# A change to a kernel

A Trainium2 kernel in raw Bass. Each change is traced through the code before it is run; then its result is given, and at the end why.

## The inputs

From the reference program:

~~~python
kernel_name = 'mk_gps_d1_gnn_r8_853ba5'
~~~

The reference program's inputs, by name, type and shape:

~~~text
x: float32 [12500, 256]
src: int32 [200000]
dst: int32 [200000]
L0_gnn_w1: float32 [256, 256]
L0_gnn_b1: float32 [256]
L0_gnn_gamma: float32 [256]
L0_gnn_beta: float32 [256]
L0_gnn_w2: float32 [256, 256]
L0_gnn_b2: float32 [256]
L0_gnn_w_gcn: float32 [256, 256]
L0_gnn_b_gcn: float32 [256]
L0_mix_wq: float32 [256, 256]
L0_mix_bq: float32 [256]
L0_mix_wk: float32 [256, 256]
L0_mix_bk: float32 [256]
L0_mix_wv: float32 [256, 256]
L0_mix_bv: float32 [256]
L0_mix_wo: float32 [256, 256]
L0_mix_bo: float32 [256]
L0_ffn_W_gat: float32 [256, 16]
L0_ffn_att_src: float32 [4, 4]
L0_ffn_att_dst: float32 [4, 4]
L0_ffn_b_gat: float32 [16]
L0_ffn_ln_gamma: float32 [16]
L0_ffn_ln_beta: float32 [16]
L0_ffn_W1: float32 [4, 256, 512]
L0_ffn_b1: float32 [4, 512]
L0_ffn_W2: float32 [4, 512, 256]
L0_ffn_b2: float32 [4, 256]
L0_ffn_edge_index: int32 [2, 131072]
~~~

## The kernel

This version passes the check below. Parts that the changes do not touch are left out, as marked.

~~~python
from contextlib import ExitStack, nullcontext
import concourse.bass as bass
from concourse import mybir
F32 = mybir.dt.float32
I32 = mybir.dt.int32
U32 = mybir.dt.uint32
U16 = mybir.dt.uint16
BF16 = mybir.dt.bfloat16
ALU = mybir.AluOpType
ACT = mybir.ActivationFunctionType
AX = mybir.AxisListType
N = 12500
D = 256
P = 128
TN = 125
NT = N // TN
SUB = 4
BN = SUB * TN
NB = N // BN
# ... lines 20 to 22 left out
E_GCN, GCN_P = 200000, 125
# ... lines 24 to 31 left out
UNIT_GCN = 1
S_GCN = steps_for(E_GCN, UNIT_GCN)
G_GCN = -(-S_GCN // P)
NE, FF = 4, 512
# ... lines 36 to 38 left out
GW = GH * NE
ROW = GW + GH
TROW = ROW + GH
SELF = 1 << 14
HALF = E_GAT // P
GC = -(-(E_GAT + N) // P)
# ... lines 45 to 50 stand in the diff
        body(i * 2 + 1, i, 1)
    if NB % 2:
        body(NB - 1, NB // 2, 0)
class Mem:
# ... lines 55 to 67 left out
    def sb(self, name, shape, dt=F32):
        return self.ctx.enter_context(self.nc.sbuf_tensor(name, shape, dt))
    def ps(self, name, shape, dt=F32):
        return self.ctx.enter_context(self.nc.psum_tensor(name, shape, dt))
    def sem(self, name):
        self.sems.append(self.nc.alloc_semaphore(name))
        return self.sems[-1]
    def gather_sem(self, name):
        self.kept.append(self.nc.alloc_semaphore(name))
        return self.kept[-1]
    def dram(self, name, shape, dt=F32):
        return self.nc.dram_tensor(name, shape, dt).ap()
def constants(nc, m, K):
    K.ident = m.sb("ident", [P, P])
    K.ones = m.sb("ones", [P, P])
    K.before = m.sb("before", [P, P])
    K.iota = m.sb("iota", [P, P])
    K.iota_h = m.sb("iota_h", [P, P], BF16)
    K.head = m.sb("head", [P, P])
    K.part = m.sb("part", [P, 1])
# ... lines 88 to 90 left out
    with nc.Block() as block:
        @block.gpsimd
        def _(pool):
            pool.memset(K.ident[:], 0.0).then_inc(q_s, 1)
            pool.memset(K.ones[:], 1.0).then_inc(q_s, 1)
            pool.memset(K.before[:], 0.0).then_inc(q_s, 1)
            pool.iota(iota_i[:], [[1, P]], base=0, channel_multiplier=0).then_inc(q_s, 1)
            pool.iota(part_i[:], [[1, 1]], base=0, channel_multiplier=1).then_inc(q_s, 1)
# ... lines 99 to 111 left out
        def _(dve):
            dve.wait_ge(q_s, 5)
            dve.tensor_copy(K.iota[:], iota_i[:]).then_inc(v_s, 1)
            dve.tensor_copy(K.iota_h[:], iota_i[:]).then_inc(v_s, 1)
# ... lines 116 to 122 left out
def places(nc, K, tag, n_part, cols, tile_h, cnt_all, base, place, unsorted=None):
    with ExitStack() as ctx:
# ... lines 125 to 137 left out
        with nc.Block() as block:
            @block.vector
            def _(dve):
                with where(dve, unsorted):
# ... lines 142 to 156 left out
                    def mark(t, e):
                        dve.tensor_scalar(eq[q, e], tile_h[q], K.iota[q, bass.ds(t, 1)], None,
                                          ALU.is_equal).then_inc(marked, 1)
# ... lines 160 to 198 left out
class Scatter:
    def __init__(self, m, tag, pairs, n_part, place, pay):
        self.pairs, self.q, self.place, self.pay = pairs, slice(0, n_part), place, pay
        self.at = m.sb(tag + "_at", [P, HALVES, BATCH], U32)
# ... lines 203 to 205 left out
    def run(self, pool, first, rounds):
        q = self.q
        def one(i, h):
            c = (i + first) * (BATCH * HALVES) + h * BATCH
            pool.tensor_copy(self.at[q, h], self.place[q, bass.ds(c, BATCH)]).then_inc(self.staged, 1)
# ... lines 211 to 233 left out
def load_edges(nc, m, K, A):
    K.unsorted = m.sb("unsorted", [1, 1], I32)
    K.gcn_pay = m.sb("gcn_pay", [P, GCN_C, 2], I32)
    K.gcn_tile = m.sb("gcn_tile", [P, GCN_C], BF16)
    K.gcn_node = m.sb("gcn_node", [P, GCN_C], BF16)
    with ExitStack() as ctx:
# ... lines 240 to 244 left out
        after = m.sb("after", [P, 1], I32)
# ... lines 246 to 252 left out
        with nc.Block() as block:
# ... lines 254 to 276 left out
            def _(dve):
# ... lines 278 to 286 left out
                done(dve.tensor_copy(K.gcn_tile[0:c], ti[0:c]))
                done(dve.scalar_tensor_tensor(K.gcn_node[0:c], ti[0:c], -float(TN), raw[0:c, 1], ALU.mult, ALU.add))
# ... lines 289 to 300 left out
def first_half(nc, K, A):
    HB = 16
    rounds = GCN_C // HB
    each = rounds // NB
    c = GCN_P
    with ExitStack() as ctx:
        m = Mem(nc, ctx)
        w1T = m.sb("w1T", [P, KC, D])
        w2 = m.sb("w2", [P, KC, D])
        wgT = m.sb("wgT", [P, KC, D])
# ... lines 311 to 319 stand in the diff
        st6 = m.sb("a_st6", [P, 2, SUB, 6])
# ... lines 321 to 328 stand in the diff
        pb = m.ps("a_pb", [P, 512])
        (w_s, both_s, numbered, node_s, tile_s, used, st_s, mv_s, eps_s, root_s, rec_s, xn_s, turned, xnT_s, h_s, hT_s,
         stat_s, deg_s, v) = (m.sem("a_" + s) for s in (
             "w", "both", "numbered", "node", "tile", "used", "st", "mv", "eps", "root", "rec", "xn", "turned", "xnT",
             "h", "hT", "stat", "deg", "v"))
        x_in = [m.sem(f"a_x_in{s}") for s in range(3)]
        stored = [m.sem(f"a_stored{s}") for s in range(2)]
        q = slice(0, TN)
        def hT(k):
            return K.acc[:].rearrange("p (k j) f -> p k (j f)", j=SUB)[:, k, 0:KC * BN].rearrange("p (c n) -> p c n", c=KC)
        with nc.Block() as block:
            @block.sync
            def _(sp):
# ... lines 342 to 348 left out
                with nc.allow_non_contiguous_dma(reason="biases"):
                    for t, a in ((b1c, A.b1), (b2c, A.b2)):
# ... lines 351 to 361 left out
            def _(pe):
                def degrees(r):
# ... lines 364 to 370 stand in the diff
                    pe.wait_ge(xn_s, (k + 1) * SUB)
                    if k:
                        pe.wait_ge(xnT_s, k * KC)
                    for ch in range(KC):
                        for j in range(SUB):
                            mm = pe.transpose(ptr[:, ch, j * TN:(j + 1) * TN], xn[q, k % 2, j, ch * P:(ch + 1) * P],
                                              K.ident[q, q])
# ... lines 378 to 400 left out
                mm.then_inc(both_s, 1)
                pe.wait_ge(numbered, 1 + KC)
# ... lines 403 to 409 stand in the diff
                def root(k):
                    act.wait_ge(eps_s, k + 1)
# ... lines 412 to 414 left out
                for k in range(NB):
# ... lines 416 to 421 left out
                        act.wait_ge(turned, k * KC + ch + 1)
                        act.copy(xnT[:, k % 2, ch], ptr[:, ch, 0:BN]).then_inc(xnT_s, 1)
# ... lines 424 to 440 stand in the diff
                    for j in range(SUB):
                        dve.bn_stats(st6[q, s, j], xin[q, k % 3, j]).then_inc(st_s, 1)
# ... lines 443 to 461 left out
                dve.tensor_copy(number, K.iota_h[:, 0:TN].unsqueeze(2).to_broadcast([P, TN, HB])).then_inc(numbered, 1)
# ... lines 463 to 478 left out
                dve.wait_ge(w_s, 16 * 5)
# ... lines 480 to 488 stand in the diff
                dve.wait_ge(both_s, 2)
# ... lines 490 to 496 stand in the diff
def table_rows(nc, K, A):
    with ExitStack() as ctx:
# ... lines 499 to 504 left out
        px = m.ps("r_px", [P, 2, SUB, D])
# ... lines 506 to 508 left out
        q = slice(0, TN)
        G = G_GCN
        wide = P * UNIT_GCN
# ... lines 512 to 525 left out
        cols = m.sb("t_cols", [P, 2, 2, P])
        ptr = m.ps("t_ptr", [P, 2, 4, P])
        t_s, split, turned, used, tile_s = (m.sem("t_" + s) for s in ("v", "split", "turned", "used", "tile"))
        fetched = m.gather_sem("t_fetched")
        TABLE = 16 + G
        at = [4 + g for g in range(G)]
        def hT(k):
            return K.acc[:].rearrange("p (k j) f -> p k (j f)", j=SUB)[:, k, 0:KC * BN].rearrange("p (c n) -> p c n", c=KC)
        with nc.Block() as block:
            @block.sync
            def _(sp):
# ... lines 537 to 539 left out
                for k in range(NB):
                    if k == 1:
                        sp.wait_ge(t_s, TABLE)
                        with nc.allow_non_contiguous_dma(reason="a small table"):
                            sp.dma_start(K.gcn_td.rearrange("(g p) -> p g", p=P), tile_i[:]).then_inc(tile_s, 16)
                    if k == 3:
                        sp.wait_ge(tile_s, 16)
                        sp.dma_start(K.gcn_tiles[:], K.gcn_td.rearrange("(a s) -> a s", a=1)).then_inc(tile_s, 16)
# ... lines 548 to 551 left out
                sp.wait_ge(tile_s, 32)
# ... lines 553 to 583 left out
            def _(act):
# ... lines 585 to 593 left out
                def rows(k):
# ... lines 595 to 604 left out
            def _(dve):
# ... lines 606 to 647 left out
                def split_up(g):
# ... lines 649 to 652 left out
                    dve.tensor_copy(cols[:, s, 0], pair[:, g, :, 0]).then_inc(split, 1)
                    dve.tensor_scalar(cols[:, s, 1], pair[:, g, :, 1], node0[:, g:g + 1], None, ALU.subtract).then_inc(split, 1)
# ... lines 655 to 658 left out
                for k in range(NB):
                    for a in range(2):
                        two = slice(2 * a, 2 * a + 2)
# ... lines 662 to 664 left out
                        dve.tensor_tensor(tmp[q, k % 2, two], px[q, k % 2, two],
                                          K.b_both[q].unsqueeze(1).to_broadcast([TN, 2, D]), ALU.add).then_inc(tmp_s, 1)
                    if k + 1 in at:
                        split_up(at.index(k + 1))
                    if k - 1 in at:
                        take(at.index(k - 1))
# ... lines 671 to 674 left out
SLOTS = S_GCN // 2
def gather_mix(nc, K, A):
    RING, HB = 4, 16
# ... lines 678 to 684 stand in the diff
        area = m.sb("m_area", [P, 9148])
        def part(at, size, shape=None, **kw):
            view = area[:, at:at + size]
            return view.rearrange(shape, **kw) if shape else view
# ... lines 689 to 708 left out
        tile_i = part(1024, 1024).bitcast(I32)
        tile_h = part(2048, 512).bitcast(BF16)
# ... lines 711 to 717 stand in the diff
        heads = m.sb("m_heads", [P, KC, P])
        rn = m.sb("m_rn", [P, 2, SUB, 8])
        cnt2, upto, ends, tot = (m.sb("m_" + s, [P, NT]) for s in ("cnt2", "upto", "ends", "tot"))
        pa = m.ps("m_pa", [P, 512])
        pb = m.ps("m_pb", [P, 512])
        pc = m.ps("m_pc", [P, 512])
# ... lines 724 to 727 left out
        (raw_s, id_s, node_s, tile_s, used, last_s, lastp) = (m.sem("d_" + s) for s in (
            "raw", "id", "node", "tile", "used", "last", "lastp"))
        in_n, out_q, in_q, in_x, out_x = ([m.sem(f"m_{x}{s}") for s in range(2)] for x in (
            "in_n", "out_q", "in_q", "in_x", "out_x"))
        half = GAT_C // HB
        X = [K.so_x[:, b] for b in range(2)]
        raw = X[1].bitcast(I32).rearrange("p (a c) -> p a c", a=2)
        loops = X[0][:, HALF:2 * HALF].bitcast(I32)
        own = K.so_own[:]
# ... lines 737 to 739 left out
        pt = m.ps("so_pt", [P, 4, P])
        loaded, made, v, turned, copied, listed, back, sign_s = (m.sem("so_" + x) for x in (
            "loaded", "made", "v", "turned", "copied", "listed", "back", "sign"))
        q = slice(0, TN)
# ... lines 744 to 752 left out
        K.goes, K.opens, K.cut = (flat[:, 4 * HALF - (i + 1) * GC:4 * HALF - i * GC] for i in range(3))
        K.gat_src = own[:, 0:GC].bitcast(U32)
        with nc.Block() as block:
            @block.gpsimd
            def _(pool):
                pool.iota(loops, [[-1, HALF]], base=E_GAT - 1, channel_multiplier=-HALF).then_inc(made, 1)
                pool.iota(odd[:], [[1, 1]], base=0, channel_multiplier=1).then_inc(made, 1)
                for g in range(S_GCN // 4):
                    if g >= RING:
                        pool.wait_ge(mm_s, 2 * (g - RING + 1))
                    for j in range(4):
                        pool.indirect_dma_start(out=rows[:, g % RING, j], out_offset=None, in_=K.table,
                                                in_offset=bass.IndirectOffsetOnAxis(
                                                    ap=K.gcn_srcT[:, 4 * g + j:4 * g + j + 1], axis=0)
                                                ).then_inc(got[g % RING], 16)
            @block.sync
            def _(sp):
# ... lines 770 to 773 left out
                sp.dma_start(bv, A.bv.rearrange("(a c o) -> a c o", a=1, c=KC).to_broadcast([P, KC, P])).then_inc(w_s, 16)
# ... lines 775 to 818 left out
            def _(pe):
                def gathered(p):
                    g, j = divmod(p, 2)
                    if j == 0:
                        pe.wait_ge(hot_s, g + 1)
                        pe.wait_ge(got[g % RING], 64 * (g // RING + 1))
# ... lines 825 to 831 stand in the diff
                    n = k * KC + o
                    if o == 0:
# ... lines 834 to 837 left out
                    for c in range(KC):
                        mm = pe.matmul(pa[:, 0:BN], wq[:, c, o * P:(o + 1) * P], xnT[:, k % 2, c], start=c == 0, stop=c == KC - 1)
# ... lines 840 to 858 left out
                def middle(i):
                    if i == 4:
                        pe.wait_ge(mid_s, 9)
                        for c in range(KC):
                            pe.transpose(pa[:, c * P:(c + 1) * P], kvm[:, c], K.ident[:])
# ... lines 864 to 872 left out
                def second(k, r):
# ... lines 874 to 884 left out
                    if r == 2:
                        pe.wait_ge(r_s, 2 * (k + 1))
                        for j in range(SUB):
                            mm = pe.transpose(pa[0:8, j * TN:(j + 1) * TN], rn[q, s, j], K.ident[q, q])
                        mm.then_inc(rT_s, 1)
                    if r in (3, 4):
                        c = r - 3
                        pe.wait_ge(rc_s, k + 1)
                        pe.matmul((pb, pa)[c][:, 0:BN], heads[0:8, c], rnT[0:8], start=True, stop=True).then_inc(b_s, 1)
# ... lines 894 to 903 left out
                def degrees(i):
                    r, b0 = divmod(4 * i, HB)
                    if b0 == 0:
# ... lines 907 to 913 stand in the diff
                def turner():
                    def turn(src, h):
                        if h[0]:
                            pe.wait_ge(copied, h[0])
                        for g in range(4):
                            mm = pe.transpose(pt[:, g], src[:, (h[1] * 4 + g) * P:(h[1] * 4 + g + 1) * P], K.ident[:])
# ... lines 920 to 955 left out
                order = turner()
                for p in range(SLOTS):
                    gathered(p)
                    k, r = divmod(p - MIX1, W1)
                    if 0 <= k < NB:
                        if r in (0, 2):
                            project_q(k, r // 2)
                        elif r in (3, 5, 7, 9):
                            project_kv(k, (r - 3) // 2)
                        elif r in (6, 8, 10, 12):
# ... lines 966 to 971 left out
                        degrees(p - HIST - W3)
# ... lines 973 to 978 stand in the diff
            def _(act):
                def q_parts(k, o):
# ... lines 981 to 985 left out
                    act.activation(qe[:, o], pa[:, 0:BN], ACT.Relu, bias=bq[:, 1, o:o + 1], scale=-1.0).then_inc(qe_s, 1)
                    if k >= 2:
                        act.wait_ge(out_q[k % 2], 16 * (k // 2))
                    act.activation(qf[:, k % 2, o], pa[:, 0:BN], ACT.Relu, bias=bq[:, 0, o:o + 1]).then_inc(qr_s, 1)
# ... lines 990 to 1002 left out
                def second(k):
# ... lines 1004 to 1006 left out
                    act.copy(rnT[0:8], pa[0:8, 0:BN]).then_inc(rc_s, 1)
# ... lines 1008 to 1053 left out
                order = copier()
                for p in range(SLOTS):
                    k, r = divmod(p - MIX1, W1)
                    if 0 <= k < NB:
                        if r in (0, 2):
                            q_parts(k, r // 2)
                        elif r in (3, 5, 7, 9):
# ... lines 1061 to 1064 left out
                    if p % 2 == 0:
                        next(order, None)
# ... lines 1067 to 1081 stand in the diff
                        if p or b:
                            dve.wait_ge(add_s, 2 * p + b)
                        dve.tensor_tensor(a, a, ps[q, p % 4, b], ALU.add).then_inc(add_s, 1)
# ... lines 1085 to 1092 left out
                def middle(i):
# ... lines 1094 to 1100 left out
                    if i == 2:
# ... lines 1102 to 1107 left out
                        dve.tensor_tensor(zc[:], mask[:], kvs[:, :, P:P + 1].to_broadcast([P, KC, 8]), ALU.mult).then_inc(mid_s, 1)
                    if i == 5:
                        dve.wait_ge(midp_s, 1)
                        dve.tensor_copy(kvT.rearrange("p c e -> p (c e)"), pa[:, 0:KC * P]).then_inc(mid_s, 1)
                        dve.tensor_copy(heads[0:8].rearrange("p c e -> p (c e)"), pb[0:8, 0:KC * P]).then_inc(mid_s, 1)
                    if i == 7:
                        dve.wait_ge(midp_s, 2)
                        dve.tensor_copy(kvw.rearrange("p c o -> p (c o)"), pa[:]).then_inc(mid_s, 1)
                def second(k, r):
# ... lines 1117 to 1125 left out
                    if r in (4, 5):
# ... lines 1127 to 1130 left out
                        dve.tensor_tensor(qs[:, c], qT[:, s, c], (pb, pa)[c][:, 0:BN], ALU.mult).then_inc(qs_s, 1)
# ... lines 1132 to 1137 left out
                        dve.tensor_tensor(two, two, (pb, pc)[a][q].rearrange("p (j f) -> p j f", j=2), ALU.add).then_inc(x_s, 1)
                def degrees(i):
# ... lines 1140 to 1151 stand in the diff
                        dve.tensor_scalar(tile_i, raw_d, 1.0 / TN, 0.5 / TN - 0.5, ALU.mult, ALU.add).then_inc(id_s, 1)
                        dve.wait_ge(id_s, 1)
                    if i == 1:
                        dve.tensor_copy(tile_h, tile_i).then_inc(id_s, 1)
                        dve.scalar_tensor_tensor(node_h, tile_i, -float(TN), raw_d, ALU.mult, ALU.add).then_inc(id_s, 1)
                    if i == 2:
                        dve.tensor_copy(number[:], K.iota_h[:, q].unsqueeze(2).to_broadcast([P, TN, HB])).then_inc(id_s, 1)
# ... lines 1159 to 1242 left out
                def lists():
# ... lines 1244 to 1271 left out
                    then(dve.tensor_scalar(K.opens, K.goes, -1.0, 1.0, ALU.mult, ALU.add))
                    yield
# ... lines 1274 to 1288 stand in the diff
                            q_sum(k, r // 2)
                        elif r in (4, 6, 8, 10):
# ... lines 1291 to 1298 left out
                    if p % 2 == 0:
                        next(order, None)
# ... lines 1301 to 1320 stand in the diff
    with ExitStack() as ctx:
# ... lines 1322 to 1334 left out
        ptr = m.ps("c_ptr", [P, 2, KC, 512])
        ph = m.ps("c_ph", [P, 2, 512])
        S = {n: m.sem("c_" + n) for n in (
            "w", "x1", "st", "mv", "eps", "root", "rec", "xf", "turned", "xfT", "h", "h_sb", "prod", "row", "trow", "out", "pass")}
# ... lines 1339 to 1341 left out
        with nc.Block() as block:
            @block.sync
            def _(sp):
                sp.dma_start(wg[:], A.W_gat.rearrange("(c p) o -> p c o", p=P)).then_inc(S["w"], 16)
                for n, a in enumerate((A.att_src, A.att_dst)):
                    sp.dma_start(att[:, n], a.rearrange("(o h) e -> o (h e)", o=1).to_broadcast([P, GW])
# ... lines 1348 to 1378 left out
            def _(dve):
# ... lines 1380 to 1417 left out
                shape = [TN, NT, GW]
# ... lines 1419 to 1467 left out
        self.b2 = m.sb("f_b2", [P, NE, D])
# ... lines 1469 to 1480 left out
def gat_experts(nc, K, A):
    W = 102
    chunks = GC // W
    at_block = [3, 5, 8, 10, 12, 15, 17, 19]
    with ExitStack() as ctx:
        m = Mem(nc, ctx)
        X = K.expert
        rows = m.sb("n_rows", [P, 3, W, TROW])
# ... lines 1489 to 1501 left out
        py = m.ps("p_py", [P, 2, 2, 512])
        head_s, v, exp_s, max_s, eaten, zeroed = (m.sem("n_" + s) for s in ("head", "v", "exp", "max", "eaten", "zeroed"))
        w_s, up_s, hh_s, down_s, xb_s, ob_s = (m.sem("p_" + s) for s in ("w", "up", "hh", "down", "xb", "ob"))
# ... lines 1505 to 1511 left out
        with nc.Block() as block:
# ... lines 1513 to 1526 left out
            def _(sp):
# ... lines 1528 to 1540 left out
                for e in range(NE):
                    sp.dma_start(X.w1[:, e], A.W1[e].rearrange("(c p) o -> p c o", p=P)).then_inc(w_s, 16)
                    sp.dma_start(X.w2[:, e], A.W2[e].rearrange("(c p) o -> p c o", p=P)).then_inc(w_s, 16)
                    sp.dma_start(X.b2[:, e], A.b2f[e:e + 1].to_broadcast([P, D])).then_inc(w_s, 16)
# ... lines 1545 to 1559 left out
                for s in range(2):
                    sp.wait_ge(stored[s], 16 * ((chunks + 1 - s) // 2))
                    sp.wait_ge(kept[s], 32 * ((EARLY + 1 - s) // 2))
                sp.wait_ge(zeroed, 17)
            @block.tensor
            def _(pe):
# ... lines 1566 to 1572 left out
                def down(k, e):
# ... lines 1574 to 1576 left out
                    for j in range(SUB):
                        X.down(pe, py, e, j).then_inc(down_s, 1)
# ... lines 1579 to 1586 left out
            def _(dve):
# ... lines 1588 to 1635 left out
                def take(k, e):
# ... lines 1637 to 1646 left out
                    for a in range(2):
                        pair = slice(2 * a, 2 * a + 2)
                        dve.wait_ge(down_s, (k * NE + e) * SUB + 2 * a + 2)
# ... lines 1650 to 1670 left out
            def _(act):
                def gelu(k, e):
                    if k or e >= 2:
                        act.wait_ge(down_s, (k * NE + e - 1) * SUB)
                    for o in range(MC):
                        act.wait_ge(up_s, k * (NE * MC) + e * MC + o + 1)
                        act.activation(X.hh[:, e % 2, o], ph[:, o, 0:BN], ACT.Gelu, bias=X.b1[:, e, o:o + 1]).then_inc(hh_s, 1)
# ... lines 1678 to 1692 left out
def gat_finish(nc, K):
    with ExitStack() as ctx:
# ... lines 1695 to 1704 left out
        part = m.sb("f_part", [P, 2, ROW])
# ... lines 1706 to 1710 left out
        with nc.Block() as block:
# ... lines 1712 to 1726 left out
            def _(pe):
# ... lines 1728 to 1732 left out
                pe.transpose(pb[:, 1], mx[r, 0:P], K.ident[r, r]).then_inc(turned, 1)
# ... lines 1734 to 1740 left out
            def _(dve):
# ... lines 1742 to 1766 left out
                for a, t in enumerate((carry[:, 0], row[:, 0:ROW])):
                    step(dve.tensor_tensor(part[:, a, 0:GW].rearrange("p (h e) -> p h e", h=GH),
                                           t[:, 0:GW].rearrange("p (h e) -> p h e", h=GH),
                                           two[:, a].unsqueeze(2).to_broadcast([P, GH, NE]), ALU.mult), wait=False)
                    step(dve.tensor_tensor(part[:, a, GW:ROW], t[:, GW:ROW], two[:, a], ALU.mult), wait=a == 1)
# ... lines 1772 to 1782 stand in the diff
        X = K.expert
        row = m.sb("e_row", [P, 3, GW])
# ... lines 1785 to 1791 left out
        ob = m.sb("z_ob", [P, RING, SUB, NE, D])
        part = m.sb("z_part", [P, RING, SUB, D])
        y = m.sb("z_y", [P, 2, SUB, D])
        ph = m.ps("z_ph", [P, MC, 512])
        py = m.ps("z_py", [P, 2, 2, 512])
        row_s, v, root, ex = (m.sem("e_" + s) for s in ("row", "v", "root", "exp"))
        gated, up_s, hh_s, down_s, y_s, part_s, sum_s = (m.sem("z_" + s) for s in (
            "gated", "up", "hh", "down", "y", "part", "sum"))
        in_o = [m.sem(f"z_in_o{s}") for s in range(RING)]
        out_o = [m.sem(f"z_out_o{s}") for s in range(RING)]
        in_x = [m.sem(f"z_in_x{s}") for s in range(2)]
        in_y = [m.sem(f"z_in_y{s}") for s in range(2)]
        out_y = [m.sem(f"z_out_y{s}") for s in range(2)]
        q = slice(0, TN)
        NY, NO = NE * SUB * 2, (NE - 1) * SUB
        with nc.Block() as block:
            @block.sync
            def _(sp):
                def out_rows(k):
                    return A.out[k * BN:(k + 1) * BN].rearrange("(j p) f -> p j f", p=TN)
                def load_late(i):
                    s = i % 2
                    if i >= 2:
                        sp.wait_ge(up_s, (i - 1) * NE * MC)
                    sp.dma_start(X.xfT[:, s], K.xfT_d[late[i]]).then_inc(in_x[s], 16)
                    if i >= 2:
                        sp.wait_ge(out_y[s], 32 * (i // 2))
                    rows_in_two(sp, y[:, s], K.x1_d[late[i]], in_y[s])
                def load_early(i):
                    s = i % RING
                    if i >= RING:
                        sp.wait_ge(sum_s, (i - RING + 1) * NO)
                    rows_in_two(sp, ob[:, s], K.o_d[ready[i]], in_o[s])
                def store_late(i):
                    sp.wait_ge(y_s, (i + 1) * NY)
                    rows_in_two(sp, out_rows(late[i]), y[:, i % 2], out_y[i % 2])
                def store_early(i):
                    sp.wait_ge(sum_s, (i + 1) * NO)
# ... lines 1830 to 1850 stand in the diff
                    sp.wait_ge(out_o[s], 32 * ((len(ready) + RING - 1 - s) // RING))
            @block.tensor
            def _(pe):
# ... lines 1854 to 1859 left out
                def down(i, e):
                    n = i * NE + e
                    pe.wait_ge(hh_s, (n + 1) * MC)
                    if n >= 2:
                        pe.wait_ge(y_s, (n - 1) * 2 * SUB)
                    for j in range(SUB):
                        X.down(pe, py, e, j).then_inc(down_s, 1)
                for i in range(len(late)):
# ... lines 1868 to 1874 left out
            def _(act):
                def gelu(i, e):
                    n = i * NE + e
                    if n >= 2:
                        act.wait_ge(down_s, (n - 1) * SUB)
                    for o in range(MC):
                        act.wait_ge(up_s, n * MC + o + 1)
                        act.activation(X.hh[:, e % 2, o], ph[:, o, 0:BN], ACT.Gelu, bias=X.b1[:, e, o:o + 1]).then_inc(hh_s, 1)
                def first_part(i):
                    s = i % RING
                    act.wait_ge(in_o[s], 32 * (i // RING + 1))
                    if i >= RING:
                        act.wait_ge(out_o[s], 32 * (i // RING))
                    for j in range(SUB):
                        t = ready[i] * SUB + j
                        act.activation(part[q, s, j], ob[q, s, j, 0], ACT.Copy, scale=K.gate[q, t, 0:1]).then_inc(part_s, 1)
                act.wait_ge(v, 10)
# ... lines 1892 to 1907 stand in the diff
                def step(ins):
                    n[0] += 1
                    ins.then_inc(v, 1)
                    dve.wait_ge(v, n[0])
                def wide(ap, width=GW):
                    return ap.unsqueeze(2).to_broadcast([TN, NT, width])
                def param(r):
                    return row[q, r].unsqueeze(1).to_broadcast([TN, NT, GW])
# ... lines 1916 to 1918 left out
                step(dve.tensor_tensor(agg[q].rearrange("p t (h e) -> p t h e", h=GH),
                                       K.gsum[q, :, 0:GW].rearrange("p t (h e) -> p t h e", h=GH),
                                       den[q].unsqueeze(3).to_broadcast([TN, NT, GH, NE]), ALU.mult))
# ... lines 1922 to 1924 left out
                step(dve.tensor_tensor(agg[q], agg[q], wide(st[q, 0]), ALU.subtract))
# ... lines 1926 to 1930 left out
                step(dve.tensor_tensor(agg[q], agg[q], wide(st[q, 1]), ALU.mult))
# ... lines 1932 to 1947 left out
                step(dve.tensor_tensor(sc[q], sc[q], wide(st[q, 2], NE), ALU.subtract))
                dve.sem_inc(root, 1)
                dve.wait_ge(ex, 1)
                step(dve.tensor_tensor(sc[q], sc[q], rank[q], ALU.mult))
                step(dve.tensor_reduce(st[q, 3], sc[q], AX.X, ALU.add))
# ... lines 1953 to 1975 stand in the diff
                    for e in range(1, NE):
                        for j in range(SUB):
                            g = K.gate[q, ready[i] * SUB + j, e:e + 1]
                            if e > 1:
# ... lines 1980 to 1990 stand in the diff
        class K:
            pass
        K.gcn_pairs = m.dram("gcn_pairs", [E_GCN + P, 2], I32)
        K.xnT_d = m.dram("xnT_d", [NB, P, KC, BN])
        K.qT_d = m.dram("qT_d", [NB, P, KC, BN])
        K.xfT_d = m.dram("xfT_d", [NB, P, KC, BN])
        K.pre_d = m.dram("pre_d", [NB, TN, SUB, D])
        K.x1_d = m.dram("x1_d", [NB, TN, SUB, D])
        K.table = m.dram("table", [N, D])
        K.gtab = m.dram("gtab", [N, TROW])
        K.gout = m.dram("gout", [LIST + P, TROW])
        K.o_d = m.dram("o_d", [EARLY, TN, SUB, NE, D])
        K.list_d = m.dram("list_d", [2 * E_GAT])
        K.gcn_td = m.dram("gcn_td", [G_GCN * P], I32)
        constants(nc, m, K)
        K.dinv = m.sb("dinv", [P, NT])
        K.gat_last = m.sb("gat_last", [P, NT], U32)
        K.gat_head = m.sb("gat_head", [P, 2], U32)
        K.whole = m.sb("gat_whole", [P, 1])
        K.so_x = m.sb("so_x", [P, 2, 2 * HALF])
        K.so_own = m.sb("so_own", [P, GC])
        with ExitStack() as c1:
# ... lines 2013 to 2015 left out
            K.gcn_tiles = m1.sb("gcn_tiles", [1, G_GCN * P], I32)
# ... lines 2017 to 2025 left out
                    K.degree = m6.sb("degree", [P, NT])
# ... lines 2027 to 2036 left out
        K.gsum = m.sb("gsum", [P, NT, TROW])
        K.expert = Expert(m)
# ... lines 2039 to 2043 left out
        K.gate = m.sb("gate", [P, NT, NE])
# ... lines 2045 to 2073 left out
~~~

## The check

Each version is built for the chip and then run in the instruction-level simulator with its race detector on. The run must end, and the outputs must be finite and agree with the reference within bounds. A version can fail by a data race, a semaphore race, a deadlock, NaN or inf, wrong values, a read of memory that it has not written, or a refusal by the build. The simulator fills memory that was never written with NaN and refuses most reads of bytes that still belong to an earlier tile. The race detector takes semaphore waits and drains, with what follows from them, as order. Queue order serves between TensorE's matmuls and transposes, except in the row-tile case below; on another engine it does not order a compute instruction's write after an earlier compute instruction's read, whatever the distance. It also counts as data races, when nothing orders them, two engines on one PSUM bank and 32-partition quadrant, reads included; two matmuls from different row tiles of one tiling mode into one bank and quadrant; and two Pool instructions in which different Q7 cores both read or both write the same 16 partitions, the cores being counted from each operand's start partition. A wait on an engine's compute instruction covers its earlier compute instructions. Most reads of SBUF or PSUM bytes last written under another tensor's name are refused, padding included.

## Change 1, to the kernel above

~~~diff
--- before.py
+++ after.py
@@ -45,6 +45,7 @@
 LIST = P * GC
 LOW, TOP = 10, 17
 EARLY = 21
+HEAD = 2
 def blocks(eng, body):
     with eng.Fori(0, NB // 2) as i:
         body(i * 2, i, 0)
@@ -311,9 +312,9 @@
         b1c = m.sb("b1c", [P, KC])
         b2c = m.sb("b2c", [P, KC])
         b2r = m.sb("b2r", [P, KC, P])
-        on, ot, number = (t[:, 0:n * HB // 2].bitcast(BF16).rearrange("p (s n b) -> p s n b", s=k, b=HB) for t, n, k in (
-            (K.so_x[:, 0], 2 * TN, 2), (K.so_x[:, 1], 2 * NT, 2), (K.so_own, TN, 1)))
-        number = number[:, 0]
+        on = K.so_x[:, 0, 0:TN * HB].bitcast(BF16).rearrange("p (s n b) -> p s n b", s=2, b=HB)
+        ot = K.so_x[:, 1, 0:NT * HB].bitcast(BF16).rearrange("p (s b n) -> p s b n", s=2, b=HB)
+        number = K.so_own[:, 0:TN * HB // 2].bitcast(BF16).rearrange("p (n b) -> p n b", b=HB)
         xin = m.sb("a_xin", [P, 3, SUB, D])
         xn = m.sb("a_xn", [P, 2, SUB, D])
         xnT = m.sb("a_xnT", [P, 2, KC, BN])
@@ -321,8 +322,9 @@
         mv = m.sb("a_mv", [P, 2, SUB, 2])
         rs = m.sb("a_rs", [P, 2, SUB, 2])
         stats = m.sb("a_stats", [P, KC, NB, 6])
+        by_tile = m.sb("a_by_tile", [P, TN])
         deg = m.sb("a_deg", [P, NT])
-        pdeg = m.ps("a_pdeg", [P, NT])
+        pdeg = m.ps("a_pdeg", [P, 2, P])
         ptr = m.ps("a_ptr", [P, KC, 512])
         ph = m.ps("a_ph", [P, KC, 512])
         pw = m.ps("a_pw", [P, 512])
@@ -364,7 +366,7 @@
                     pe.wait_ge(node_s, r + 1)
                     pe.wait_ge(tile_s, r + 1)
                     for b in range(HB):
-                        mm = pe.matmul(pdeg[q], on[0:c, r % 2, :, b], ot[0:c, r % 2, :, b], start=r == 0 and b == 0,
+                        mm = pe.matmul(pdeg[0:NT, 0, q], ot[0:c, r % 2, b], on[0:c, r % 2, :, b], start=r == 0 and b == 0,
                                        stop=r == rounds - 1 and b == HB - 1)
                     mm.then_inc(used, 1)
                 def turn(k):
@@ -403,7 +405,9 @@
                 for a in range(KC):
                     mm = pe.matmul(pb[:, 0:D], b2r[:, a], wgT[:, a], start=a == 0, stop=a == KC - 1)
                 mm.then_inc(both_s, 1)
-                pe.wait_ge(deg_s, 2)
+                pe.wait_ge(deg_s, 1)
+                pe.transpose(pdeg[q, 1, 0:NT], by_tile[0:NT], K.ident[0:NT, 0:NT]).then_inc(both_s, 1)
+                pe.wait_ge(deg_s, 3)
                 pe.matmul(pb[:, D:D + NT], K.ones[q], K.degree[q], start=True, stop=True).then_inc(both_s, 1)
             @block.scalar
             def _(act):
@@ -424,17 +428,19 @@
                     for o in range(KC):
                         act.wait_ge(h_s, k * KC + o + 1)
                         act.activation(hT(k)[:, o], ph[:, o, 0:BN], ACT.Identity, bias=b1c[:, o:o + 1]).then_inc(hT_s, 1)
-                act.wait_ge(deg_s, 1)
+                act.wait_ge(deg_s, 2)
                 act.activation(deg[q], deg[q], ACT.Sqrt).then_inc(root_s, 1)
             @block.vector
             def _(dve):
                 def onehot(r):
                     if r >= 2:
                         dve.wait_ge(used, r - 1)
-                    for out, ids, width, sem in ((on, K.gcn_node, TN, node_s), (ot, K.gcn_tile, NT, tile_s)):
-                        dve.tensor_tensor(out[0:c, r % 2], number[0:c, 0:width],
-                                          ids[0:c, r * HB:(r + 1) * HB].unsqueeze(1).to_broadcast([c, width, HB]),
-                                          ALU.is_equal).then_inc(sem, 1)
+                    cols = slice(r * HB, (r + 1) * HB)
+                    dve.tensor_tensor(on[0:c, r % 2], number[0:c], K.gcn_node[0:c, cols].unsqueeze(1).to_broadcast([c, TN, HB]),
+                                      ALU.is_equal).then_inc(node_s, 1)
+                    wide = [c, HB, NT]
+                    dve.tensor_tensor(ot[0:c, r % 2], K.iota_h[0:c, 0:NT].unsqueeze(1).to_broadcast(wide),
+                                      K.gcn_tile[0:c, cols].unsqueeze(2).to_broadcast(wide), ALU.is_equal).then_inc(tile_s, 1)
                 def statistics(k):
                     s = k % 2
                     dve.wait_ge(x_in[k % 3], 32 * (k // 3 + 1))
@@ -480,9 +486,11 @@
                 for a in range(KC):
                     dve.tensor_scalar(b2r[:, a], K.ones[:], b2c[:, a:a + 1], None, ALU.mult).then_inc(numbered, 1)
                 dve.wait_ge(used, rounds)
-                dve.tensor_scalar(deg[q], pdeg[q], 1.0, None, ALU.add).then_inc(deg_s, 1)
-                dve.tensor_copy(K.degree[q], pdeg[q]).then_inc(deg_s, 1)
+                dve.tensor_copy(by_tile[0:NT], pdeg[0:NT, 0, q]).then_inc(deg_s, 1)
                 of_h(NB - 1)
+                dve.wait_ge(both_s, 3)
+                dve.tensor_scalar(deg[q], pdeg[q, 1, 0:NT], 1.0, None, ALU.add).then_inc(deg_s, 1)
+                dve.tensor_copy(K.degree[q], pdeg[q, 1, 0:NT]).then_inc(deg_s, 1)
                 dve.wait_ge(stat_s, NB * KC)
                 for o in range(KC):
                     dve.bn_aggr(K.hmv[:, o], stats[:, o].rearrange("p n s -> p (n s)")).then_inc(v, 1)
@@ -490,7 +498,7 @@
                 dve.tensor_copy(K.both[:].rearrange("p c f -> p (c f)"), pw[:]).then_inc(v, 1)
                 dve.wait_ge(root_s, NB + 1)
                 dve.reciprocal(K.dinv[q], deg[q]).then_inc(v, 1)
-                dve.wait_ge(both_s, 3)
+                dve.wait_ge(both_s, 4)
                 dve.tensor_copy(K.b_both[:], pb[:, 0:D]).then_inc(v, 1)
                 dve.tensor_copy(K.cnt[:], pb[:, D:D + NT]).then_inc(v, 1)
                 dve.wait_ge(v, KC + 4)
@@ -678,7 +686,7 @@
     with ExitStack() as ctx:
         m = Mem(nc, ctx)
         rows = m.sb("g_rows", [P, RING, 4, D])
-        hot = m.sb("g_hot", [P, 3, 4, TN])
+        hot = m.sb("g_hot", [P, 4, 4, TN])
         ps = m.ps("g_ps", [P, 4, 2, D])
         hot_s, mm_s, add_s = (m.sem("g_" + s) for s in ("hot", "mm", "add"))
         got = [m.gather_sem(f"g_got{h}") for h in range(RING)]
@@ -711,7 +719,8 @@
         node_h = part(2560, 512).bitcast(BF16)
         number = part(3072, 1000).bitcast(BF16).rearrange("p (n b) -> p n b", b=HB)
         on = part(4072, 2000).bitcast(BF16).rearrange("p (s n b) -> p s n b", s=2, b=HB)
-        ot = part(6072, 1600).bitcast(BF16).rearrange("p (s n b) -> p s n b", s=2, b=HB)
+        ot = part(6072, 1600).bitcast(BF16).rearrange("p (s b n) -> p s b n", s=2, b=HB)
+        by_tile = part(7672, TN)
         bq = m.sb("m_bq", [P, 2, KC])
         mask = m.sb("m_mask", [P, KC, 8])
         zc = m.sb("m_zc", [P, KC, 8])
@@ -825,7 +834,7 @@
                     if p >= 4:
                         pe.wait_ge(add_s, 2 * p - 6)
                     for b in range(2):
-                        mm = pe.matmul(ps[q, p % 4, b], hot[:, g % 3, 2 * j + b], rows[:, g % RING, 2 * j + b],
+                        mm = pe.matmul(ps[q, p % 4, b], hot[:, g % 4, 2 * j + b], rows[:, g % RING, 2 * j + b],
                                        start=True, stop=True, skip_group_check=True)
                     mm.then_inc(mm_s, 1)
                 def project_q(k, o):
@@ -907,7 +916,7 @@
                         pe.wait_ge(node_s, r + 1)
                         pe.wait_ge(tile_s, r + 1)
                     for b in range(b0, b0 + 4):
-                        mm = pe.matmul(pa[q, 0:NT], on[:, r % 2, :, b], ot[:, r % 2, :, b], start=r == 0 and b == 0,
+                        mm = pe.matmul(pa[0:NT, q], ot[:, r % 2, b], on[:, r % 2, :, b], start=r == 0 and b == 0,
                                        stop=r == half - 1 and b == HB - 1)
                     if b0 + 4 == HB:
                         mm.then_inc(used, 1)
@@ -973,6 +982,8 @@
                     if p % 2 == 0:
                         next(order, None)
                 pe.wait_ge(last_s, 1)
+                pe.transpose(pa[q, 0:NT], by_tile[0:NT], K.ident[0:NT, 0:NT]).then_inc(lastp, 1)
+                pe.wait_ge(last_s, 2)
                 pe.matmul(pb[:, 0:NT], K.ones[q], cnt2[q], start=True, stop=True).then_inc(lastp, 1)
                 pe.matmul(pc[q, 0:NT], K.before[q, q], cnt2[q], start=True, stop=True).then_inc(lastp, 1)
             @block.scalar
@@ -1067,15 +1078,18 @@
             @block.vector
             def _(dve):
                 def build(g):
-                    if g >= 3:
-                        dve.wait_ge(mm_s, 2 * (g - 2))
+                    if g >= 4:
+                        dve.wait_ge(mm_s, 2 * (g - 3))
                     shape = [P, 4, TN]
-                    dve.tensor_tensor(hot[:, g % 3], K.iota[:, q].unsqueeze(1).to_broadcast(shape),
+                    dve.tensor_tensor(hot[:, g % 4], K.iota[:, q].unsqueeze(1).to_broadcast(shape),
                                       K.gcn_dstT[:, 4 * g:4 * g + 4].unsqueeze(2).to_broadcast(shape), ALU.is_equal
                                       ).then_inc(hot_s, 1)
-                def add(p):
-                    tiles = [dve.value_load(K.gcn_tiles[0:1, 2 * p + b:2 * p + b + 1], min_val=0, max_val=NT - 1)
-                             for b in range(2)]
+                def tiles_of(g):
+                    _, four = nc.values_load_multi_w_load_instructions(
+                        K.gcn_tiles[0:1, 4 * g:4 * g + 4], [mybir.EngineType.DVE], min_val=0, max_val=NT - 1,
+                        skip_runtime_bounds_check_because="written above as min(count, NT - 1), and a count is not negative")
+                    return four
+                def add(p, tiles):
                     dve.wait_ge(mm_s, p + 1)
                     for b in range(2):
                         a = K.acc[q, bass.ds(tiles[b], 1), :].rearrange("p a f -> p (a f)")
@@ -1140,12 +1154,16 @@
                     r, at = divmod(i, W3)
                     if at > 1:
                         return
-                    out, ids, width, sem = ((on, node_h, TN, node_s), (ot, tile_h, NT, tile_s))[at]
+                    cols = slice(r * HB, (r + 1) * HB)
                     if r >= 2:
                         dve.wait_ge(used, r - 1)
-                    dve.tensor_tensor(out[:, r % 2], number[:, 0:width],
-                                      ids[:, r * HB:(r + 1) * HB].unsqueeze(1).to_broadcast([P, width, HB]),
-                                      ALU.is_equal).then_inc(sem, 1)
+                    if at == 0:
+                        dve.tensor_tensor(on[:, r % 2], number, node_h[:, cols].unsqueeze(1).to_broadcast([P, TN, HB]),
+                                          ALU.is_equal).then_inc(node_s, 1)
+                    else:
+                        wide = [P, HB, NT]
+                        dve.tensor_tensor(ot[:, r % 2], K.iota_h[:, 0:NT].unsqueeze(1).to_broadcast(wide),
+                                          tile_h[:, cols].unsqueeze(2).to_broadcast(wide), ALU.is_equal).then_inc(tile_s, 1)
                 def numbers(i):
                     if i == 0:
                         dve.wait_ge(raw_s, 16)
@@ -1274,15 +1292,18 @@
                     then(dve.tensor_scalar(K.cut, K.goes, -1.0, BIG, ALU.add, ALU.mult))
                 order, after = sorter(), lists()
                 build(0)
+                build(1)
                 dve.memset(ve[:, :, :, P:P + 1], 1.0).then_inc(one_s, 1)
                 dve.wait_ge(w_s, 16 * 9)
                 dve.tensor_scalar(bq[:, 1], bq[:, 0], -1.0, None, ALU.mult).then_inc(one_s, 1)
                 dve.tensor_tensor(b_out[0:1, 0], b_out[0:1, 0], b_out[0:1, 1], ALU.add).then_inc(one_s, 1)
                 dve.memset(K.gat_last[:], 0).then_inc(one_s, 1)
                 for p in range(SLOTS):
-                    if p % 2 == 0 and p // 2 + 1 < S_GCN // 4:
-                        build(p // 2 + 1)
-                    add(p)
+                    if p % 2 == 0:
+                        tiles = tiles_of(p // 2)
+                        if p // 2 + 2 < S_GCN // 4:
+                            build(p // 2 + 2)
+                    add(p, tiles[p % 2 * 2:p % 2 * 2 + 2])
                     k, r = divmod(p - MIX1, W1)
                     if 0 <= k < NB:
                         if r in (1, 3):
@@ -1301,20 +1322,22 @@
                     if p >= HIST - 40 and p % 2 == 1:
                         next(after, None)
                 dve.wait_ge(used, half)
+                dve.tensor_copy(by_tile[0:NT], pa[0:NT, q]).then_inc(last_s, 1)
+                dve.wait_ge(lastp, 1)
                 dve.tensor_copy(cnt2[q], pa[q, 0:NT]).then_inc(last_s, 1)
-                dve.wait_ge(lastp, 2)
-                dve.wait_ge(last_s, 1)
+                dve.wait_ge(lastp, 3)
+                dve.wait_ge(last_s, 2)
                 dve.tensor_copy(tot[:], pb[:, 0:NT]).then_inc(last_s, 1)
                 dve.tensor_tensor(upto[q], cnt2[q], pc[q, 0:NT], ALU.add).then_inc(last_s, 1)
-                dve.wait_ge(last_s, 3)
+                dve.wait_ge(last_s, 4)
                 dve.tensor_tensor_scan(ends[:], tot[:], tot[:], 0.0, ALU.add, ALU.bypass).then_inc(last_s, 1)
-                dve.wait_ge(last_s, 4)
+                dve.wait_ge(last_s, 5)
                 dve.tensor_tensor(ends[:], ends[:], tot[:], ALU.subtract).then_inc(last_s, 1)
-                dve.wait_ge(last_s, 5)
+                dve.wait_ge(last_s, 6)
                 dve.tensor_tensor(upto[q], upto[q], ends[q], ALU.add).then_inc(last_s, 1)
-                dve.wait_ge(last_s, 6)
+                dve.wait_ge(last_s, 7)
                 dve.tensor_scalar(ends[:], K.iota[:, 0:NT], float(TN), K.part[:], ALU.mult, ALU.add).then_inc(last_s, 1)
-                dve.wait_ge(last_s, 7)
+                dve.wait_ge(last_s, 8)
                 dve.wait_ge(one_s, 4)
                 dve.tensor_tensor(K.gat_last[q], upto[q], ends[q], ALU.add).then_inc(last_s, 1)
 def second_norm(nc, K, A):
@@ -1772,11 +1795,13 @@
                 step(dve.tensor_tensor(new[:, 0:ROW], part[:, 0], part[:, 1], ALU.add))
                 assert n[0] == 19
 def finale(nc, K, A):
-    late = list(range(EARLY, NB))
-    order = []
-    for i, k in enumerate(late):
-        order += [k] + list(range(EARLY * i // len(late), EARLY * (i + 1) // len(late)))
-    ready = [k for k in order if k < EARLY]
+    late, ready = list(range(EARLY, NB)), list(range(EARLY))
+    parts = len(late) * NE
+    ahead = [HEAD + (EARLY - HEAD) * (n + 1) // parts for n in range(parts)]
+    order = [("ready", i) for i in range(HEAD if parts else EARLY)]
+    for n in range(parts):
+        order.append(("late", n))
+        order += [("ready", i) for i in range(ahead[n - 1] if n else HEAD, ahead[n])]
     RING = 3
     with ExitStack() as ctx:
         m = Mem(nc, ctx)
@@ -1830,21 +1855,21 @@
                     rows_in_two(sp, out_rows(ready[i]), part[:, i % RING], out_o[i % RING])
                 for n, a in enumerate((A.b_gat, A.ln_gamma, A.ln_beta)):
                     sp.dma_start(row[:, n], a.rearrange("(a o) -> a o", a=1).to_broadcast([P, GW])).then_inc(row_s, 16)
-                load_late(0)
+                if late:
+                    load_late(0)
                 for i in range(RING):
                     load_early(i)
-                load_late(1)
-                for k in order:
-                    if k in late:
-                        i = late.index(k)
-                        store_late(i)
-                        if i + 2 < len(late):
-                            load_late(i + 2)
-                    else:
-                        i = ready.index(k)
+                if late:
+                    load_late(1)
+                for kind, i in order:
+                    if kind == "ready":
                         store_early(i)
                         if i + RING < len(ready):
                             load_early(i + RING)
+                    elif i % NE == NE - 1:
+                        store_late(i // NE)
+                        if i // NE + 2 < len(late):
+                            load_late(i // NE + 2)
                 for s in range(2):
                     sp.wait_ge(out_y[s], 32 * ((len(late) + 1 - s) // 2))
                 for s in range(RING):
@@ -1892,16 +1917,14 @@
                 act.activation(st[q, 1], st[q, 1], ACT.Sqrt).then_inc(root, 1)
                 act.wait_ge(root, 2)
                 act.activation(sc[q], sc[q], ACT.Exp).then_inc(ex, 1)
-                gelu(0, 0)
-                gelu(0, 1)
+                for n in range(min(2, parts)):
+                    gelu(0, n)
                 act.wait_ge(gated, 1)
-                for k in order:
-                    if k in late:
-                        i = late.index(k)
-                        for e in range(2 if i == 0 else 0, NE):
-                            gelu(i, e)
-                    else:
-                        first_part(ready.index(k))
+                for kind, i in order:
+                    if kind == "ready":
+                        first_part(i)
+                    elif 2 <= i + 1 < parts:
+                        gelu((i + 1) // NE, (i + 1) % NE)
             @block.vector
             def _(dve):
                 n = [0]
@@ -1953,23 +1976,23 @@
                 step(dve.reciprocal(st[q, 3], st[q, 3]))
                 step(dve.tensor_tensor(K.gate[q], sc[q], wide(st[q, 3], NE), ALU.mult))
                 dve.sem_inc(gated, 1)
-                def weigh_late(i):
+                def weigh_late(i, e):
                     s = i % 2
-                    dve.wait_ge(in_y[s], 32 * (i // 2 + 1))
-                    for e in range(NE):
-                        n0 = i * NY + e * (2 * SUB)
-                        for j in range(SUB):
-                            g = K.gate[q, late[i] * SUB + j, e:e + 1]
-                            if n0:
-                                dve.wait_ge(y_s, n0 - SUB + j + 1)
-                            dve.scalar_tensor_tensor(y[q, s, j], X.b2[q, e], g, y[q, s, j], ALU.mult, ALU.add).then_inc(y_s, 1)
-                        for j in range(SUB):
-                            g = K.gate[q, late[i] * SUB + j, e:e + 1]
-                            if j % 2 == 0:
-                                dve.wait_ge(down_s, (i * NE + e) * SUB + j + 2)
-                            dve.wait_ge(y_s, n0 + j + 1)
-                            dve.scalar_tensor_tensor(y[q, s, j], py[q, e % 2, j // 2, (j % 2) * D:(j % 2 + 1) * D], g,
-                                                     y[q, s, j], ALU.mult, ALU.add).then_inc(y_s, 1)
+                    if e == 0:
+                        dve.wait_ge(in_y[s], 32 * (i // 2 + 1))
+                    n0 = i * NY + e * (2 * SUB)
+                    for j in range(SUB):
+                        g = K.gate[q, late[i] * SUB + j, e:e + 1]
+                        if n0:
+                            dve.wait_ge(y_s, n0 - SUB + j + 1)
+                        dve.scalar_tensor_tensor(y[q, s, j], X.b2[q, e], g, y[q, s, j], ALU.mult, ALU.add).then_inc(y_s, 1)
+                    for j in range(SUB):
+                        g = K.gate[q, late[i] * SUB + j, e:e + 1]
+                        if j % 2 == 0:
+                            dve.wait_ge(down_s, (i * NE + e) * SUB + j + 2)
+                        dve.wait_ge(y_s, n0 + j + 1)
+                        dve.scalar_tensor_tensor(y[q, s, j], py[q, e % 2, j // 2, (j % 2) * D:(j % 2 + 1) * D], g,
+                                                 y[q, s, j], ALU.mult, ALU.add).then_inc(y_s, 1)
                 def weigh_early(i):
                     s = i % RING
                     dve.wait_ge(part_s, (i + 1) * SUB)
@@ -1980,11 +2003,11 @@
                                 dve.wait_ge(sum_s, i * NO + (e - 2) * SUB + j + 1)
                             dve.scalar_tensor_tensor(part[q, s, j], ob[q, s, j, e], g, part[q, s, j], ALU.mult, ALU.add
                                                      ).then_inc(sum_s, 1)
-                for k in order:
-                    if k in late:
-                        weigh_late(late.index(k))
+                for kind, i in order:
+                    if kind == "ready":
+                        weigh_early(i)
                     else:
-                        weigh_early(ready.index(k))
+                        weigh_late(i // NE, i % NE)
 def program(nc, A):
     with ExitStack() as ctx:
         m = Mem(nc, ctx)
~~~

### Trace

1. The hunks, in order.
- `HEAD = 2` is new.
- `first_half`: `on`, `ot`, `number` become separate views. `ot` turns from (s n b) to (s b n). `a_by_tile` [128,125] is new, and `pdeg` grows to [128,2,128].
- `degrees` there: operands swap, output `pdeg[0:NT, 0, q]`. A PE transpose into `pdeg[q, 1, 0:NT]` is added. `deg_s` runs to 3 and `both_s` to 4.
- ACT waits `deg_s` 2. `onehot` builds `ot` from `K.iota_h` and `gcn_tile`.
- `gather_mix`: `hot` has 4 slots, `ot` is reshaped, `by_tile` is `part(7672, TN)`. The histogram swaps operands in `pa`; a transpose is added; `last_s` and `lastp` shift by one.
- `tiles_of` loads four indices per group; `build` runs two groups ahead.
- `finale`: `order` holds ("ready", i) and ("late", n) items, and SP, ACT and DVE follow it; `weigh_late` takes one expert.

2. View sizes in `first_half`, with TN=125, NT=100, HB=16. `on` is 125·16 = 2000 fp32 words, or 4000 bf16 = 2·125·16. `ot` is 1600 words, 3200 bf16 = 2·16·100. `number` is 1000 words, 2000 bf16 = 125·16. The old `n * HB // 2` gave 2000, 1600 and 1000 too, so the footprints are the same.

3. `onehot`: the output `ot[0:c, r % 2]` is [125,16,100]. `K.iota_h[0:c, 0:NT]` broadcast over b and `gcn_tile[0:c, cols]` broadcast over n give the same shape. Ids are at most 99, exact in bf16. `K.iota_h` is written in the `constants` block. Is the slot free for r=2? `dve.wait_ge(used, r - 1)` asks 1, after round 0's last matmul. For the last r it asks rounds−2. Both writes follow that wait.

4. The degree matmul: stationary `ot[0:c, r % 2, b]` is [125,100], moving `on[0:c, r % 2, :, b]` is [125,125], output [100 tiles,125 nodes]. That is the transpose of the old count. `pdeg` is 2·128·4 = 1024 bytes, still within one bank.

5. Does the added transpose clash with DVE in that bank? DVE waits `used, rounds`, copies `by_tile[0:NT]` from `pdeg[0:NT, 0, q]`, and increments `deg_s` to 1. PE waits `deg_s` 1 and writes `pdeg[q, 1, 0:NT]`: [100,125] in, [125,100] out, identity 100×100, all fp32. All of `by_tile[0:NT]` was written. DVE waits `both_s` 3 before reading. The Trainium skill's PSUM page says a starting matmul clears bits over the bank, not data; slot 0 is already consumed anyway.

6. Counts. On PE, `both_s` is 1 and 2 from the two products, 3 from the transpose, 4 from the total. `deg_s` is 1 for `by_tile`, 2 for `deg`, 3 for `K.degree`. ACT's Sqrt needs `deg` and waits 2; PE's total needs `K.degree` and waits 3; DVE reads `pb` after 4. Each semaphore has one incrementing engine.
Can `of_h(NB - 1)`, now between, lock up? PE's wait on `deg_s` 1 is satisfied before `of_h`, and the wait stands at PE's end, behind the visible product tail. DVE's `both_s` 3 also needs `numbered` 1+KC, whose increments DVE issued earlier. No cycle appears; `of_h` itself is not printed.

7. `gather_mix`, `hot`: `build(g)` for g=4 waits `mm_s` 2, which is pairs 0 and 1, the users of slot 0. For general g, slot g%4 was read by pairs 2(g−4) and 2(g−4)+1, ending at count 2(g−3). PE waits `hot_s` g+1 and reads `g % 4`. Builds 0 and 1 precede the loop; at p=0 comes 2, at p=2 comes 3, at p=4 comes 4 with `mm_s` 2. `add(3)` has already waited 4, so this wait adds no cycle. The guard `p // 2 + 2 < S_GCN // 4` ends at the last group.

8. `tiles_of(p // 2)` gives entries 4g..4g+3. Pair p=2g takes 0:2, p=2g+1 takes 2:4; formerly it was 2p+b, the same entries. The bound 0..99 rests on the writer's `min`, whose line is left out. Four index registers now live over two slots. The helper's register handling is not shown, and nothing printed speaks against it.

9. Histogram in `pa`: `ot[:, r % 2, b]` is [128,100], `on` [128,125], output `pa[0:NT, q]`, 500 bytes per partition. Slot waits on `used` are as before.
`by_tile` takes words 7672..7796 of the 9148-word area; `ot` ends at 7672, so there is no overlap with the listed histogram views. Could another view lie there and still be in use? Lines 689 to 708 are left out. The write comes after `dve.wait_ge(used, half)`, at the end of DVE's stream, and the tensor name stays `m_area`.

10. The tail: DVE copies `by_tile`, `last_s` 1. PE waits 1, transposes into `pa[q, 0:NT]`, `lastp` 1. DVE waits it and copies `cnt2`, `last_s` 2. PE waits 2, writes `pb` and `pc`, `lastp` 3. DVE waits 3, then `tot` (3), `upto` (4), scan (5), subtract (6), `upto` (7), `ends` (8), `gat_last` (9). The waits 4, 5, 6, 7, 8 cover every reuse: `ends` is rewritten only after 7, when `upto` has read it. DVE never touches `pa` while PE writes it.

11. `finale` order: `late` is 21..24, `parts` 16, `ahead[n]` = 2 + 19(n+1)//16, so ahead[0]=3, ahead[7]=11, ahead[15]=21. The order runs ready 0, 1, late 0, ready 2, late 1, ..., late 15, then ready 19 and 20. Each ready index appears once and ascends.

12. Deadlock there? ACT does gelu 0 and 1 first, then gelu n+1 at item late n: late 1 gives 2, late 14 gives 15, late 15 none. DVE's late n waits `down_s` up to 4n+4, which needs gelu n, at ACT item late n−1. Gelu n waits `down_s` 4(n−1), meaning down n−2. Down n waits `y_s` 8(n−1), meaning DVE's late n−2. `first_part(i)` needs SP's load and store at item ready i−3, which wait for DVE's item ready i−3. Every dependency points to an earlier or equal item, so there is no cycle. PE's loop is partly left out but unchanged.

13. `store_late` runs at n%4=3, waiting `y_s` 32(k+1), which is what four experts give. `load_late(2)` then waits `up_s` 16 and `out_y` 32. `weigh_late` waits `in_y` at e=0, before touching `y`. Within the chain, for n0=8, j=0 it waits `y_s` 5, the first product of expert 0. `weigh_early` between parts uses `part` and `sum_s` only. `py` half n%2 is rewritten after `y_s` 8(n−1), when part n−2 has read it.

14. Space: `a_by_tile` adds 500 bytes and `hot` 2000 per partition; totals cannot be formed from the printed lines.

15. Weighing: the shifted counts, swapped shapes and new item order all close on printed lines. The riskiest new access is the write of `by_tile` at word 7672 of the shared area; it is placed behind `dve.wait_ge(used, half)`, and PE's read of it behind `pe.wait_ge(last_s, 1)`. The unseen area views, the SBUF total and the index-load helper leave some doubt. A pass is forecast.

Verdict before the run: it passes the check (chance of passing: 84 in 100).

### Result

The version passed the check. It also gave the right result on a Trainium2 chip.

## Why change 1 passed

A near version failed with a data race:

~~~text
RaceCondition: Single-core race (core 0)
WRITE(m_ends) without proper synchronization with prior op READ(m_ends) which is DVE instruction #3673, but this WRITE is only synchronized with DVE instructions through #3672.
Prior Instruction I-39026 : DVE TensorTensor wait:S[d_last]>=6 out=[dt.float32@m_upto_set:[[100, 125], [1, 100]]] in=[dt.float32@m_upto_set:[[100, 125], [1, 100]], dt.float32@m_ends_set:[[100, 125], [1, 100]]] op=AluOpType.add  update:S[d_last]++1
[cut]
~~~

From that version to this one:

~~~diff
--- before.py
+++ after.py
@@ -1336,7 +1336,7 @@
                 dve.wait_ge(last_s, 6)
                 dve.tensor_tensor(upto[q], upto[q], ends[q], ALU.add).then_inc(last_s, 1)
-                dve.wait_ge(last_s, 6)
+                dve.wait_ge(last_s, 7)
                 dve.tensor_scalar(ends[:], K.iota[:, 0:NT], float(TN), K.part[:], ALU.mult, ALU.add).then_inc(last_s, 1)
-                dve.wait_ge(last_s, 7)
+                dve.wait_ge(last_s, 8)
                 dve.wait_ge(one_s, 4)
                 dve.tensor_tensor(K.gat_last[q], upto[q], ends[q], ALU.add).then_inc(last_s, 1)
~~~

The change puts one more copy, `by_tile`, at the head of the count on `last_s`, so every later value moves up by one. `cnt2` makes 2, `tot` 3, the first `upto` 4, the scan 5, the subtract 6, the second `upto` 7, and the rewrite of `ends` 8.

The easiest place to break is that rewrite. The second `upto` reads `ends[q]`, and the next DVE instruction writes `ends[:]`. The line that keeps it right is `dve.wait_ge(last_s, 7)`, which is met only after that read completes.

The near version waits 6 there. The subtract has already made 6, so the wait says nothing of the read. Its message names this pair: the TensorTensor waiting `S[d_last]>=6`, then a write of `m_ends`. The deciding rule is the checker's: on DVE, queue order does not order a write after an earlier read.

The near version's final `dve.wait_ge(last_s, 7)` also missed the `ends` write at 8, which `K.gat_last` reads. The cut message does not reach it (not run). The Trainium skill's VectorE page says its DRAIN does not make a same-engine read-after-write safe, so that second slip is likely real on a chip.

The trace in hindsight. Step 10 decided it: it recounts `last_s` from 1 to 9 and states that `ends` is rewritten "only after 7, when `upto` has read it", which is exactly what the near version lacked. Recomputed, no count is false. Step 13 is loose where it says that `weigh_early` "uses `part` and `sum_s` only": the printed code also waits on `part_s` and reads `ob` and `K.gate`, none of which `weigh_late` writes, so its conclusion stands.

Step 15 names `by_tile` at word 7672 as the riskiest access; the near run points instead at the `ends` rewrite, which step 10 had closed.

Step 6 rested on the unprinted `of_h`, step 8 on the unprinted `min` and helper, step 9 on the unprinted area views, and step 14 on a space total that could not be formed. The pass settles these doubts for this version and these inputs.

To carry over. When an added instruction shifts a semaphore's count, recount each later wait on it. Check that a DVE write over a buffer read by the previous DVE instruction stands behind a wait or a drain that covers that read, and that the next reader stands behind one that covers the write.
